# A change to a kernel

A Trainium2 kernel in Tile. Each change is traced through the code before it is run; then its result is given, and at the end why.

## The inputs

The reference program's inputs, by name, type and shape:

~~~text
L0_attn_x: float32 [8, 512, 256]
L0_attn_w_gate: float32 [256, 4]
L0_attn_w_q: float32 [256, 128]
L0_attn_w_k: float32 [4, 256, 128]
L0_attn_w_v: float32 [4, 256, 256]
L0_attn_w_gk1: float32 [4, 256, 16]
L0_attn_w_gk2: float32 [4, 16, 128]
L0_attn_b_gk: float32 [4, 128]
L0_attn_w_ks: float32 [256, 128]
L0_attn_w_vs: float32 [256, 256]
L0_attn_w_gk1s: float32 [256, 16]
L0_attn_w_gk2s: float32 [16, 128]
L0_attn_b_gks: float32 [128]
L0_attn_w_g: float32 [256, 256]
L0_attn_w_o: float32 [256, 256]
L0_attn_norm_w: float32 [64]
L0_ffn_Ws: float32 [256, 8]
L0_ffn_bs: float32 [8]
L0_ffn_W1: float32 [8, 256, 1024]
L0_ffn_b1: float32 [8, 1024]
L0_ffn_W2: float32 [8, 1024, 256]
L0_ffn_b2: float32 [8, 256]
~~~

## The kernel

This version passes the check below. Parts that the changes do not touch are left out, as marked.

~~~python
from contextlib import ExitStack
import concourse.bass as bass
import concourse.tile as tile
from concourse import mybir
from concourse._compat import with_exitstack
F32 = mybir.dt.float32
I32 = mybir.dt.int32
BF16 = mybir.dt.bfloat16
AF = mybir.ActivationFunctionType
ALU = mybir.AluOpType
AX = mybir.AxisListType
P = 128
B, S, D = 8, 512, 256
NC = S // P
# ... lines 15 to 17 left out
H, HK, HV = 4, 32, 64
DK, DV = H * HK, H * HV
M = 4
# ... lines 21 to 27 left out
CH = 64
# ... lines 29 to 35 left out
E, F = 8, 1024
K = N // E
NJ = K // P
NF = F // P
ROW = D + E
# ... lines 41 to 75 left out
def _constants():
# ... lines 77 to 79 left out
    c = {
# ... lines 81 to 95 left out
        "apart": np.tile((np.arange(S) % CH != 0)[None, :], (P, 1)),
# ... lines 97 to 144 left out
):
    nc = tc.nc
    PSUM = bass.MemoryType.PSUM
    out_rows = out.rearrange("b s d -> (b s) d")
# ... lines 149 to 156 left out
    def aux(name):
        return psum["mm"].tile([P, 512], F32, tag="aux", bufs=2, name=name)
    def acc_bank(name):
        return psum["acc"].tile([P, 512], F32, tag="acc", name=name)
    def two_banks(name):
        return psum["mm"].tile([P, 2, 512], F32, tag="pair", bufs=1, name=name)
# ... lines 163 to 165 left out
    keep = cpool.tile([P, CH], I32, name="keep")
# ... lines 167 to 170 left out
    ident, ones = C("ident"), C("ones")
    mhalf = cpool.tile([P, H * NC], F32, name="mhalf")
    nc.gpsimd.memset(mhalf, -0.5)
    rows = dpool.tile([N, ROW], F32, name="rows")
    rows_v = rows.rearrange("(n p) f -> p n f", p=P)
    prob = cpool.tile([P, 2, E, NT // 2], F32, name="prob")
    nc.scalar.preload_act_table_set("natural_log_exp_and_others")
# ... lines 178 to 190 stand in the diff
        return mv, inv_sqrt(pool, mv[:, :, 1], 1.0, n, f"ln_{name}")
    def normalised(src, dst, mv, r):
        for c in range(src.shape[1]):
            nc.vector.tensor_scalar(
                dst[:, c, 0:D], src[:, c, :], mv[:, c, 0:1], r[:, c : c + 1], ALU.subtract, ALU.mult
# ... lines 196 to 198 left out
    def transposed(dst, src, name, bank=aux):
        for k in range(2):
            tp = bank(f"tp_{name}_{k}")
            for c in range(NC):
                nc.tensor.transpose(tp[:, c * P : (c + 1) * P], src[:, c, k * P : (k + 1) * P], ident)
            if k == 0:
                nc.vector.tensor_copy(dst[:, k, :], tp)
            else:
                nc.scalar.copy(dst[:, k, :], tp)
    wp = ctx.enter_context(tc.tile_pool(name="wp", bufs=1))
    wg = wp.tile([P, 2, DV + M], F32, name="wg")
# ... lines 210 to 248 left out
    def gate_and_logits(bp, sp, up, b, xnT):
        gate = bp.tile([P, NC, DV], F32, tag="gate", name=f"gate_{b}")
# ... lines 251 to 264 left out
            ls = up.tile([P, NC // 2 * DV], F32, tag="sq", name=f"ls_{b}_{i}")
# ... lines 266 to 273 left out
    def routing(sp, b, lg):
# ... lines 275 to 282 left out
        ahead = sp.tile([P, NC, M, M], F32, tag="ahead", name=f"ahead_{b}")
        tie = sp.tile([P, NC, M, M], F32, tag="tie", name=f"tie_{b}")
# ... lines 285 to 320 left out
    def head_norms(sp, up, b, halves):
        ms = sp.tile([P, NC, H], F32, tag="ms", name=f"ms_{b}")
        for i in range(NC // 2):
            sq = up.tile([P, 2, DV], F32, tag="sq", name=f"sq_{b}_{i}")
# ... lines 325 to 332 left out
    def projected_out(up, b, xt, halves, gate, ri):
        for i in range(NC // 2):
            og = up.tile([P, 2, DV], F32, tag="og", name=f"og_{b}_{i}")
# ... lines 336 to 342 left out
            tp = aux(f"otp_{b}_{i}")
# ... lines 344 to 348 left out
            ot = up.tile([P, 4 * P], F32, tag="ot", name=f"ot_{b}_{i}")
# ... lines 350 to 363 left out
    def expert_inputs(bp, sp, b, xt):
        xr = bp.tile([P, NC, ROW], F32, tag="xn", name=f"xr_{b}")
# ... lines 366 to 368 left out
        rp = aux(f"rp_{b}")
# ... lines 370 to 378 left out
        re = sp.tile([P, NC, E], F32, tag="re", name=f"re_{b}")
# ... lines 380 to 385 left out
        rm = sp.tile([P, NC], F32, tag="rm", name=f"rm_{b}")
        nc.vector.tensor_reduce(rm, re, AX.X, ALU.max)
        nc.vector.tensor_tensor(re, re, rm.unsqueeze(2).to_broadcast([P, NC, E]), ALU.subtract)
        nc.scalar.activation(re, re, AF.Exp)
        nc.vector.tensor_reduce(rm, re, AX.X, ALU.add)
        nc.vector.reciprocal(rm, rm)
        nc.vector.tensor_tensor(xr[:, :, D:], re, rm.unsqueeze(2).to_broadcast([P, NC, E]), ALU.mult)
        lo = b * NC % (NT // 2)
        nc.vector.tensor_copy(prob[:, b * 2 // B, :, lo : lo + NC].rearrange("p e c -> p c e"), xr[:, :, D:])
        nc.sync.dma_start(out=rows_v[:, b * NC : (b + 1) * NC, :], in_=xr)
    def finish(bp, sp, up, b, xt, halves, gate):
        ri = head_norms(sp, up, b, halves)
        projected_out(up, b, xt, halves, gate, ri)
        expert_inputs(bp, sp, b, xt)
    NG = 1 + M // 2
    far = cpool.tile([P, B * NG * NCH], F32, name="far")
    squares = cpool.tile([P, 2 * NS + 1], F32, name="squares")
    def attention_by_chunks():
        with ExitStack() as actx:
            wc = actx.enter_context(tc.tile_pool(name="wc", bufs=1))
# ... lines 406 to 412 stand in the diff
            load(0)
            load_weights()
            at = wc.tile([P, NCH // 2, H, CH], F32, name="at")
            nc.gpsimd.memset(at, 0.0)
            vbuf = [wc.tile([P, NC, 2, DV], F32, name=f"vals{i}") for i in range(2)]
            for t in vbuf:
                for i in range(2):
                    nc.gpsimd.memset(t[(1 - i) * CH : (2 - i) * CH, :, i, :], 0.0)
# ... lines 421 to 428 stand in the diff
            nc.vector.tensor_scalar(row_of, C("token")[:, :NC], 1.0, None, ALU.add)
            wgk = wc.tile([P, 2, NS, DK], F32, name="wgk")
            def low_rank(m):
                tp = bank(f"w1t_{m}")
                for k in range(2):
                    nc.tensor.transpose(tp[:LOW, k * P : (k + 1) * P], wgk1[:, k, m, :], ident)
                w1t = up.tile([LOW, 2 * P], F32, tag="w1t", name=f"w1t_{m}")
                nc.vector.tensor_copy(w1t, tp[:LOW, : 2 * P])
# ... lines 437 to 446 left out
            def gathered(dst, table, ids):
                nc.gpsimd.indirect_dma_start(
                    out=dst, out_offset=None, in_=table, in_offset=bass.IndirectOffsetOnAxis(ap=ids, axis=0)
                )
            def turned(dst, src, name, pair=True):
                n = src.shape[1]
                both = two_banks(f"tp_{name}") if pair else None
                for k in range(2):
                    tp = both[:, k, :] if pair else aux(f"tp_{name}_{k}")
                    for c in range(n):
                        nc.tensor.transpose(tp[:, c * P : (c + 1) * P], src[:, c, k * P : (k + 1) * P], ident)
                    if not pair:
                        nc.scalar.copy(dst[:, k, :], tp[:, : n * P])
                if pair:
                    nc.scalar.copy(dst, both[:, :, : n * P])
            def a_moments(b):
                state[b]["of_a"] = moments(sp, state[b]["x"], f"a{b}")
            def a_rows(b):
                q = state[b]
                q["xn"] = bp.tile([P, NC, D], F32, tag="xn", name=f"xn_{b}")
                normalised(q["x"], q["xn"], *q["of_a"])
                q["xrows"] = dpool.tile([1 + S, D], F32, name=f"xrows_{b}")
                nc.sync.dma_start(out=q["xrows"][0:1, :], in_=zero)
                nc.sync.dma_start(out=q["xrows"][1:, :].rearrange("(c p) d -> p c d", p=P), in_=q["xn"])
                q["yrows"] = dpool.tile([1 + M * CAP, DV], F32, name=f"yrows_{b}")
                nc.sync.dma_start(out=q["yrows"][0:1, :], in_=zero)
            def a_turned(b, pair=True):
                q = state[b]
                q["xT"] = bp.tile([P, 2, S], F32, tag="xT", bufs=4, name=f"xnT_{b}")
# ... lines 476 to 482 stand in the diff
                        nc.tensor.matmul(
                            gp[:, : DV + M],
                            lhsT=q["xT"][:, k, c * P : (c + 1) * P],
# ... lines 486 to 489 left out
                    nc.scalar.copy(q["gate"][:, c, :], gp[:, : DV + M])
            def silu_log(b, i):
                q = state[b]
                ls = q["ls", i] = up.tile([P, NC // 2, DV], F32, tag="sq", name=f"ls_{b}_{i}")
                nc.scalar.activation(ls, q["gate"][:, 2 * i : 2 * i + 2, :DV], AF.Abs)
                nc.scalar.activation(ls, ls, AF.Exp, scale=-1.0)
                nc.scalar.activation(ls, ls, AF.Ln, bias=1.0)
            def silu_sum(b, i):
                q = state[b]
                ls = q["ls", i]
                nc.vector.scalar_tensor_tensor(ls, q["gate"][:, 2 * i : 2 * i + 2, :DV], 0.0, ls, ALU.min, ALU.subtract)
            def silu_exp(b, i):
                nc.scalar.activation(state[b]["ls", i], state[b]["ls", i], AF.Exp)
            def silu(b, i):
                q = state[b]
                gf = q["gate"][:, 2 * i : 2 * i + 2, :DV]
                nc.vector.tensor_tensor(gf, gf, q["ls", i], ALU.mult)
            def chosen(b):
                q = state[b]
                lg_in = q["gate"][:, :, DV:]
                mx = sp.tile([P, NC], F32, tag="mx", name=f"mx_{b}")
                nc.vector.tensor_reduce(mx, lg_in, AX.X, ALU.max)
                lg = sp.tile([P, NC, M], F32, tag="lg", name=f"lg_{b}")
                nc.vector.tensor_tensor(lg, lg_in, mx.unsqueeze(2).to_broadcast([P, NC, M]), ALU.subtract)
                nc.vector.tensor_scalar(lg, lg, LN_TINY, None, ALU.max)
                q["ex"] = sp.tile([P, NC, M], F32, tag="ex", name=f"ex_{b}")
# ... lines 516 to 523 stand in the diff
                nc.vector.tensor_tensor(
                    tie.rearrange("p c m j -> p c (m j)"), tie.rearrange("p c m j -> p c (m j)"), lower, ALU.mult
                )
                nc.vector.tensor_tensor(ahead, ahead, tie, ALU.add)
                sel = q["sel"] = sp.tile([P, NC, M], F32, tag="sel", name=f"sel_{b}")
                nc.vector.tensor_reduce(sel, ahead, AX.X, ALU.add)
# ... lines 530 to 534 left out
            def counted(b):
                q = state[b]
# ... lines 537 to 616 left out
            def kept_tokens(b, *pairs):
                q = state[b]
                for n in pairs:
                    if n % 2 == 0:
                        q["xc", n // 2] = bp.tile([P, NC, D], F32, tag="xc", name=f"xc_{b}_{n // 2}")
                    src = bp.tile([P, 2], I32, tag="src", bufs=4, name=f"src_{b}_{n}")
# ... lines 623 to 625 left out
            def output_places(b):
                q = state[b]
# ... lines 628 to 631 left out
                nc.vector.tensor_reduce(tot, rw, AX.X, ALU.add)
                nc.vector.reciprocal(tot, tot)
                nc.vector.tensor_tensor(rw, rw, tot.unsqueeze(2).to_broadcast([P, NC, M]), ALU.mult)
                nc.vector.tensor_tensor(rw, rw, kept, ALU.mult)
                at_row = sp.tile([P, NC, M], F32, tag="at_row", name=f"at_row_{b}")
                nc.vector.tensor_tensor(
                    at_row, kept, C("first_row").unsqueeze(1).to_broadcast([P, NC, M]), ALU.mult
                )
                nc.vector.tensor_tensor(at_row, at_row, minus, ALU.subtract)
                two = sp.tile([P, 2, NC], F32, tag="two", bufs=3, name=f"two_{b}")
                nc.vector.tensor_reduce(two[:, 0, :], at_row, AX.X, ALU.max)
                nc.vector.tensor_reduce(two[:, 1, :], at_row, AX.X, ALU.add)
                nc.vector.tensor_tensor(two[:, 1, :], two[:, 1, :], two[:, 0, :], ALU.subtract)
                q["two"] = two
                wts = q["wts"] = bp.tile([P, 2, NC], F32, tag="wts", name=f"wts_{b}")
                nc.vector.tensor_tensor(
                    at_row, at_row, two[:, 0, :].unsqueeze(2).to_broadcast([P, NC, M]), ALU.is_equal
                )
                nc.vector.tensor_tensor(at_row, at_row, rw, ALU.mult)
                nc.vector.tensor_reduce(wts[:, 0, :], at_row, AX.X, ALU.add)
                nc.vector.tensor_reduce(wts[:, 1, :], rw, AX.X, ALU.add)
                nc.vector.tensor_tensor(wts[:, 1, :], wts[:, 1, :], wts[:, 0, :], ALU.subtract)
            def outputs_of(b, *tiles):
                q = state[b]
                for c in tiles:
                    y = q["y", c] = bp.tile([P, 2, DV], F32, tag="y", bufs=NC, name=f"y_{b}_{c}")
                    dst = bp.tile([P, 2], I32, tag="dst", bufs=4, name=f"dst_{b}_{c}")
                    nc.vector.tensor_copy(dst, q["two"][:, :, c])
                    for i in range(2):
                        gathered(y[:, i, :], q["yrows"], dst[:, i : i + 1])
            HALVES = range(NC // 2)
            def combined(b, halves=HALVES):
                q = state[b]
                for j in halves:
                    for c in (2 * j, 2 * j + 1):
                        o = q["o"][:, c, :]
                        for i in range(2):
                            nc.vector.scalar_tensor_tensor(
                                o, q["y", c][:, i, :], q["wts"][:, i, c : c + 1], o, ALU.mult, ALU.add
                            )
# ... lines 672 to 677 stand in the diff
                    ms = sp.tile([P, 2 * H], F32, tag="ms", name=f"ms_{b}_{j}")
                    nc.vector.tensor_reduce(ms, q["sq", j].rearrange("p c (h v) -> p (c h) v", h=H), AX.X, ALU.add)
                    q["ri", j] = inv_sqrt(sp, ms, 1.0 / HV, 2 * H, f"o{b}_{j}")
            def o_gated(b, halves=HALVES):
                q = state[b]
                for j in halves:
                    og = q["og", j] = up.tile([P, 2, DV], F32, tag="og", name=f"og_{b}_{j}")
                    nc.vector.tensor_tensor(
                        og.rearrange("p c (h v) -> p (c h) v", h=H),
                        q["o"][:, 2 * j : 2 * j + 2, :].rearrange("p c (h v) -> p (c h) v", h=H),
                        q["ri", j].unsqueeze(2).to_broadcast([P, 2 * H, HV]),
                        ALU.mult,
                    )
# ... lines 691 to 706 stand in the diff
                    yp = q["yp", j] = aux(f"yp_{b}_{j}")
                    for i in range(2):
                        for k in range(2):
                            n = 2 * i + k
                            nc.tensor.matmul(
                                yp[:, i * D : (i + 1) * D],
                                lhsT=q["ot"][:, j, n * P : (n + 1) * P],
# ... lines 714 to 717 left out
            def residual(b, halves=HALVES):
                q = state[b]
# ... lines 720 to 722 left out
                cs = slice(2 * halves[0], 2 * halves[-1] + 2)
                nc.sync.dma_start(out=out[b].rearrange("(c p) d -> p c d", p=P)[:, cs, :], in_=q["x"][:, cs, :])
            def f_moments(b, halves=HALVES):
                for j in halves:
                    state[b]["of_f", j] = moments(sp, state[b]["x"][:, 2 * j : 2 * j + 2, :], f"f{b}_{j}")
            def f_rows(b, halves=HALVES):
                q = state[b]
                if halves[0] == 0:
                    q["xr"] = bp.tile([P, NC, ROW], F32, tag="xn", name=f"xr_{b}")
                for j in halves:
                    cs = slice(2 * j, 2 * j + 2)
                    normalised(q["x"][:, cs, :], q["xr"][:, cs, :], *q["of_f", j])
            def f_turned(b, halves=HALVES):
                q = state[b]
                if halves[0] == 0:
                    q["xrT"] = bp.tile([P, 2, S], F32, tag="xrT", bufs=1, name=f"xrT_{b}")
                cs = slice(2 * halves[0], 2 * halves[-1] + 2)
# ... lines 740 to 746 stand in the diff
                            rp[:, c * E : (c + 1) * E],
                            lhsT=q["xrT"][:, k, c * P : (c + 1) * P],
                            rhs=wsel[:, k, :],
                            start=(k == 0),
                            stop=(k == 1),
                        )
# ... lines 753 to 773 stand in the diff
                lo = b * NC % (NT // 2) + c0
                nc.vector.tensor_copy(prob[:, b * 2 // B, :, lo : lo + n].rearrange("p e c -> p c e"), xr[:, :, D:])
                nc.sync.dma_start(out=rows_v[:, b * NC + c0 : b * NC + c0 + n, :], in_=xr)
# ... lines 777 to 791 stand in the diff
                    for m, ts in [(M, slice(0, S))] if same else self.mems:
                        for k in range(2):
                            nc.tensor.matmul(
                                pp[:, ts], lhsT=w(k, m), rhs=self.xT[:, k, ts], start=(k == 0), stop=(k == 1)
                            )
                    return pp
                def tokens(self):
                    u = self.u
                    if self.gi == 0:
                        return
                    self.xT = bp.tile([P, 2, S], F32, tag="xT", bufs=4, name=f"xcT_{u}")
                    turned(self.xT, state[self.b]["xc", self.gi - 1], f"c{u}", False)
                def gates(self):
                    u = self.u
                    if self.gi == 0:
                        self.xT = state[self.b]["xT"]
                    zp = self.projected(lambda k, m: wgk[:, k, m, :], "zp", False)
                    self.az = az = up.tile([P, S], F32, tag="az", bufs=1, name=f"az_{u}")
                    self.rz = rz = up.tile([P, S], F32, tag="rz", bufs=1, name=f"rz_{u}")
# ... lines 811 to 816 left out
                def values(self):
                    self.vals = vbuf[self.i % 2]
                    for i in range(NC // 2):
# ... lines 820 to 831 left out
                        for j in range(2):
                            js = slice(j * CH, (j + 1) * CH)
                            nc.scalar.copy(
                                self.vals[js, 2 * i : 2 * i + 2, j, :], vp[js, :].rearrange("p (c f) -> p c f", c=2)
                            )
                def decays(self):
                    u, b, gi = self.u, self.b, self.gi
                    gs, rz = self.az, self.rz
                    nc.vector.tensor_tensor(rz, rz, gs, ALU.add)
                    nc.vector.tensor_tensor_scan(gs, C("apart"), rz, 0.0, ALU.mult, ALU.add)
                    g3 = gs.rearrange("p (c t) -> p c t", t=CH)
                    mid = up.tile([P, NCH], F32, tag="mid", name=f"mid_{u}")
                    nc.vector.tensor_copy(mid, g3[:, :, CH // 2 - 1])
                    nc.vector.tensor_tensor(g3, g3, mid.unsqueeze(2).to_broadcast([P, NCH, CH]), ALU.subtract)
                    self.ka = up.tile([P, S], F32, tag="ka", bufs=1, name=f"ka_{u}")
                    nc.scalar.activation(self.ka, gs, AF.Exp, scale=1.0 / GATE_NORM)
                    self.qa = up.tile([P, S], F32, tag="qa", name=f"qa_{u}")
                    nc.scalar.activation(self.qa, gs, AF.Exp, scale=-1.0 / GATE_NORM)
                    lo = (b * NG + gi) * NCH
                    nc.vector.tensor_tensor(far[:, lo : lo + NCH], mid, g3[:, :, CH - 1], ALU.max)
                    self.wm = wms[gi]
                    step = up.tile([P, NCH], F32, tag="step", name=f"step_{u}")
                    nc.vector.tensor_tensor(step[:, : NCH - 1], g3[:, : NCH - 1, CH - 1], mid[:, 1:], ALU.add)
                    r = len(self.runs)
                    used = NCH // r - 1
                    nc.scalar.activation(
                        self.wm.rearrange("p v (r c) -> p v r c", r=r)[:, :, :, :used],
                        step.rearrange("p (r c) -> p r c", r=r)[:, :, :used].unsqueeze(1).to_broadcast([P, HV, r, used]),
# ... lines 860 to 867 left out
                def heads_apart(self):
                    self.qh = qh = up.tile([P, 2, S], F32, tag="qh", name=f"qh_{self.u}")
                    for i in range(2):
                        nc.scalar.activation(qh[:, i, :], self.qa, AF.Copy, scale=C("odd")[:, i : i + 1])
                def scores(self):
                    u, ka = self.u, self.ka
                    pair = two_banks(f"sc_{u}")
                    sc = [pair[:, g, :].rearrange("p (n h t) -> p n h t", h=2, t=CH) for g in range(2)]
                    half = CH // 2
                    for c in range(NCH):
                        i, p = c % 2, c // 2
                        for r in range(2):
                            lo = c * CH + r * half
                            js = slice(i * CH + r * half, i * CH + (r + 1) * half)
# ... lines 882 to 895 left out
                def turned_keys(self):
                    tp = bank(f"ktp_{self.u}")
# ... lines 898 to 901 left out
                def direct(self):
                    self.op = [acc_bank(f"op_{self.u}_{g}").rearrange("p (n f) -> p n f", f=P) for g in range(2)]
                    for i in range(2):
                        for c in range(NCH):
                            p, js = c // 2, slice(c % 2 * CH, (c % 2 + 1) * CH)
                            for g in range(2):
                                h = 2 * g + i
                                nc.tensor.matmul(
# ... lines 910 to 914 left out
                                    skip_group_check=True,
                                )
                def states(self):
# ... lines 918 to 920 left out
                    for p in range(NC):
                        for h in range(H):
                            hs = slice(h * HK, (h + 1) * HK)
                            nc.tensor.matmul(
                                kvs[hs, 2 * p : 2 * p + 2, :],
                                lhsT=kn[:, p * P + h * HK : p * P + (h + 1) * HK],
                                rhs=vals[:, p, :, h * HV : (h + 1) * HV],
# ... lines 928 to 930 left out
                    us = up.tile([P, HV, NCH], F32, tag="us", bufs=1, name=f"us_{u}")
                    nc.vector.tensor_tensor_scan(
                        us.rearrange("p v c -> p (v c)"),
                        kv,
                        self.wm.rearrange("p v c -> p (v c)"),
# ... lines 936 to 939 left out
                    self.st = up.tile([P, NCH, 2, HV], F32, tag="st", bufs=1, name=f"st_{u}")
                    for i in range(2):
                        nc.scalar.activation(
                            self.st[:, :, i, :], us.rearrange("p v c -> p c v"), AF.Copy, scale=C("odd")[:, i : i + 1]
# ... lines 944 to 949 stand in the diff
                            nc.tensor.matmul(
                                self.op[g][self.half(g, c), c // 2, :],
                                lhsT=self.qa[hs, c * CH : (c + 1) * CH],
                                rhs=self.st[hs, c - 1].rearrange("p i v -> p (i v)"),
                                start=False,
# ... lines 955 to 960 stand in the diff
                        nc.vector.tensor_copy(og[i * CH : (i + 1) * CH, :, P:], self.op[1][self.half(1, i)])
                    if gi == 0:
                        state[b]["o"] = og
                        return
                    nc.sync.dma_start(
                        out=state[b]["yrows"][1 + (gi - 1) * S : 1 + gi * S, :].rearrange("(n p) f -> p n f", p=P), in_=og
                    )
            def weight_square(n):
                w = wq if n == 2 * NS else (wk, wv)[n % 2][:, :, n // 2, :]
                size = 2 * (DV if n % 2 and n < 2 * NS else DK)
# ... lines 971 to 977 stand in the diff
            def put(i, slot, rank, fn, *args):
                slots.setdefault((i, slot), []).append((rank, fn, args))
# ... lines 980 to 995 stand in the diff
                put(i - 2, "A", 1, counted, b)
                put(i - 2, "V", 0, placed, b)
                put(i - 2, "D", 0, who_product, b)
                put(i - 2, "S", 0, own_rows, b)
                put(i - 2, "Y", 0, spread_product, b)
                put(i - 2, "W", 1, kept_rows, b)
                put(i - 2, "W", 1, kept_tokens, b, 0)
                put(i - 2, "W", 6, kept_tokens, b, 1)
                put(i - 1, "V", 3, kept_tokens, b, 2)
                put(i - 1, "W", 0, kept_tokens, b, 3)
                put(i - 2, "W", 5, output_places, b)
                for n in range(2):
                    put(NG * b - 2, "X", 2, silu_log, b, n)
# ... lines 1009 to 1033 stand in the diff
                if i > 0:
                    if n:
                        n.gates()
                    run(i, "A")
# ... lines 1038 to 1040 left out
                    run(i, "V")
                g.scores()
                g.turned_keys()
                if i > 0:
                    run(i, "B")
                    if n:
                        n.decays()
                    run(i, "X")
                g.direct()
                run(i, "D")
                g.states()
                run(i, "S")
# ... lines 1053 to 1093 left out
            a_moments(1)
            a_rows(1)
            output_places(0)
            b1p = bank("b1p")
            nc.tensor.transpose(b1p[:, : E * NF], b1r, ident[: E * NF, : E * NF])
            nc.vector.tensor_copy(b1s, b1p[:, : E * NF])
            for i in range(2):
                silu_log(0, i)
                silu_sum(0, i)
                silu_exp(0, i)
                silu(0, i)
            in_turn(groups[0])
# ... lines 1106 to 1119 stand in the diff
            bp = actx.enter_context(tc.tile_pool(name="bpb", bufs=2))
            sp = actx.enter_context(tc.tile_pool(name="spb", bufs=2))
            up = actx.enter_context(tc.tile_pool(name="upb", bufs=1))
            xp = actx.enter_context(tc.tile_pool(name="xpb", bufs=3))
            xs = {0: load_x(xp, 0)}
# ... lines 1125 to 1130 left out
            more = wb_.tile([P, P + DV], F32, name="more")
# ... lines 1132 to 1136 left out
            at = [wb_.tile([P, H, P], F32, name=f"atb{i}") for i in range(n_at)]
            qbd = [wb_.tile([P, H, S], F32, name=f"qbd{i}") for i in range(n_q)]
            low_t = [wb_.tile([ONE_ROW + 1, S], F32, name=f"low_t{i}") for i in range(2)]
# ... lines 1140 to 1144 left out
            for b in range(B):
# ... lines 1146 to 1152 left out
                gate, lg = gate_and_logits(bp, sp, up, b, xnT)
# ... lines 1154 to 1190 left out
                for m in range(NS):
# ... lines 1192 to 1269 left out
                    tp = bank(f"ktp_{u}")
# ... lines 1271 to 1274 left out
                    state = [None]
# ... lines 1276 to 1286 left out
                    for c in range(NC):
                        cs = slice(c * P, (c + 1) * P)
# ... lines 1289 to 1292 left out
                        for l, size in enumerate(BLOCKS):
                            n, half = P // size, size // 2
# ... lines 1295 to 1304 left out
                        for l, size in enumerate(BLOCKS):
                            n, half = P // size, size // 2
# ... lines 1307 to 1332 left out
                        for h in range(H):
                            nc.tensor.matmul(
# ... lines 1335 to 1339 left out
                                skip_group_check=True,
                            )
                        if c > 0:
                            nc.tensor.matmul(
# ... lines 1344 to 1348 left out
                                skip_group_check=True,
                            )
                finish(bp, sp, up, b, xt, op, gate)
    def experts(way, beside=None):
        with ExitStack() as ectx:
            tk = ectx.enter_context(tc.tile_pool(name=f"tk{way}", bufs=1))
# ... lines 1355 to 1379 left out
            nc.vector.tensor_copy(same, C("same"))
# ... lines 1381 to 1430 left out
            one = ones[:, 0:1].to_broadcast([P, 2 * P])
# ... lines 1432 to 1482 left out
            idx = tk.tile([P, E * NJ], I32, name=f"idx{way}")
# ... lines 1484 to 1486 left out
            def find_tokens(e):
# ... lines 1488 to 1503 left out
                nc.vector.tensor_scalar(num[:, :, 1, :], oa, C("token")[:, 0:1], None, ALU.mult)
                who = found[e] = bank(f"who_{e}{way}")
                for n in range(NT):
                    j = n % 4
                    nc.tensor.matmul(
# ... lines 1509 to 1513 left out
                        skip_group_check=True,
                    )
            def found_tokens(e):
# ... lines 1517 to 1527 left out
                part = fp.tile([P, 2, NJ], F32, tag="part", name=f"part_{e}{way}")
                nc.vector.tensor_reduce(part, pick.rearrange("p k (u i) -> p k i u", u=4), AX.X, ALU.add)
                nc.vector.scalar_tensor_tensor(
                    idx[:, e * NJ : (e + 1) * NJ], part[:, 0, :], float(P), part[:, 1, :], ALU.mult, ALU.add
                )
            def gather(e, behind=None):
                xg = fp.tile([P, NJ, ROW], F32, tag="xg", name=f"xg_{e}{way}")
                for j in range(NJ):
                    i = e * NJ + j
                    ins = nc.gpsimd.indirect_dma_start(
                        out=xg[:, j, :],
                        out_offset=None,
                        in_=rows,
                        in_offset=bass.IndirectOffsetOnAxis(ap=idx[:, i : i + 1], axis=0),
                    ).ins
# ... lines 1543 to 1548 stand in the diff
                for k in range(2):
                    tp = bank(f"tp_e{e}_{k}{way}")
                    for j in range(NJ):
                        nc.tensor.transpose(
                            tp[:, j * P : (j + 1) * P], xgs[e][:, j, k * P : (k + 1) * P], ident
                        )
                    ins = (nc.vector.tensor_copy if k == 0 else nc.scalar.copy)(xgTs[e][:, k, :], tp).ins
                return ins
            digits(slice(0, 1))
# ... lines 1558 to 1560 left out
            digits(slice(1, E))
# ... lines 1562 to 1564 left out
            for e in range(E):
                if e + 2 < E:
                    weights[e + 2] = load_expert(e + 2)
                if e > 0 and e + 1 < E:
# ... lines 1569 to 1581 left out
                if e + 2 < E:
                    find_tokens(e + 2)
                for j in range(NJ):
                    if j == 1 and e + 2 < E:
                        found_tokens(e + 2)
                    if j == 2 and e + 1 < E:
                        turned_tokens(e + 1)
                    yp = aux(f"eyp_{e}_{j}{way}")
                    for f in range(NF):
                        nc.tensor.matmul(
                            yp[:, :D],
                            lhsT=hT[:, f, j * P : (j + 1) * P],
                            rhs=w2[:, f, :],
                            start=(f == 0),
                            stop=(f == NF - 1),
                        )
# ... lines 1598 to 1611 stand in the diff
        nc.vector.tensor_reduce(bad[:, 0:1], far, AX.X, ALU.max)
        nc.vector.tensor_scalar(bad[:, 0:1], bad[:, 0:1], REACH * GATE_NORM, None, ALU.is_gt)
        nc.vector.tensor_reduce(bad[:, 1:2], squares, AX.X, ALU.add)
        n_bad = bank("n_bad")
# ... lines 1616 to 1618 left out
    with ExitStack() as pctx:
        psum_pools(pctx, "", 2)
        attention_by_chunks()
        experts("", first_way_failed)
    n = nc.values_load(bad_i[0:1, 0:1], min_val=0, max_val=P + 1)
    with tc.If(n > 0), ExitStack() as pctx:
        psum_pools(pctx, "_2", 4)
        attention_by_blocks()
        experts("_2")
# ... lines 1628 to 1673 left out
~~~

## The check

Each version is built for the chip and then run in the instruction-level simulator with its race detector on. The run must end, and the outputs must be finite and agree with the reference within bounds. A version can fail by a data race, a semaphore race, a deadlock, NaN or inf, wrong values, a read of memory that it has not written, or a refusal by the build. The simulator fills memory that was never written with NaN and refuses most reads of bytes that still belong to an earlier tile. Tile gives a tile its slot at its first write; tiles of one tag take their slots in the order in which the code first writes them, while other ready work may be reordered; a deadlock over slots is found when the kernel is built. The race detector takes semaphore waits and drains, with what follows from them, as order. Queue order serves between TensorE's matmuls and transposes, except in the row-tile case below; on another engine it does not order a compute instruction's write after an earlier compute instruction's read, whatever the distance. It also counts as data races, when nothing orders them, two engines on one PSUM bank and 32-partition quadrant, reads included; two matmuls from different row tiles of one tiling mode into one bank and quadrant; and two Pool instructions in which different Q7 cores both read or both write the same 16 partitions, the cores being counted from each operand's start partition. A wait on an engine's compute instruction covers its earlier compute instructions. Most reads of SBUF or PSUM bytes last written under another tensor's name are refused, padding included.

## Change 1, to the kernel above

~~~diff
--- before.py
+++ after.py
@@ -178,13 +178,13 @@
     def inv_sqrt(pool, sums, scale, n, name):
         v = pool.tile([P, n], F32, tag="isq_v", name=f"isq_v_{name}")
         nc.vector.tensor_scalar(v, sums, scale, EPS, ALU.mult, ALU.add)
-        r = pool.tile([P, n], F32, tag="isq_r", name=f"isq_r_{name}")
+        r = pool.tile([P, n], F32, tag="isq_r", bufs=4, name=f"isq_r_{name}")
         nc.gpsimd.tensor_tensor(r, v, mhalf[:, :n], ALU.pow)
         return r
     def moments(pool, src, name):
         n = src.shape[1]
         st = pool.tile([P, n, 6], F32, tag="ln_st", name=f"ln_st_{name}")
-        mv = pool.tile([P, n, 2], F32, tag="ln_mv", name=f"ln_mv_{name}")
+        mv = pool.tile([P, n, 2], F32, tag="ln_mv", bufs=4, name=f"ln_mv_{name}")
         for c in range(n):
             nc.vector.bn_stats(st[:, c, :], src[:, c, :])
             nc.vector.bn_aggr(mv[:, c, :], st[:, c, :])
@@ -406,7 +406,7 @@
             bp = actx.enter_context(tc.tile_pool(name="bp", bufs=2))
             sp = actx.enter_context(tc.tile_pool(name="sp", bufs=2))
             up = actx.enter_context(tc.tile_pool(name="up", bufs=2))
-            xp = actx.enter_context(tc.tile_pool(name="xp", bufs=4))
+            xp = actx.enter_context(tc.tile_pool(name="xp", bufs=5))
             state = [{} for _ in range(B)]
             def load(b):
                 state[b]["x"] = load_x(xp, b)
@@ -421,8 +421,7 @@
             wms = [wc.tile([P, HV, NCH], F32, name=f"wm{i}") for i in range(NG)]
             for t in wms:
                 nc.gpsimd.memset(t, 0.0)
-            zero = wc.tile([1, D], F32, name="zero")
-            nc.gpsimd.memset(zero, 0.0)
+            zero = vbuf[0][CH : CH + 1, 0, 0, :]
             nbgk = wc.tile([P, NS], F32, name="nbgk")
             nc.vector.tensor_scalar(nbgk, bgk, -1.0, None, ALU.mult)
             row_of = wc.tile([P, NC], F32, name="row_of")
@@ -476,7 +475,7 @@
                 turned(q["xT"], q["xn"], f"a{b}", pair)
             def gate_products(b):
                 q = state[b]
-                q["gate"] = bp.tile([P, NC, DV + M], F32, tag="gate", bufs=3, name=f"gate_{b}")
+                q["gate"] = bp.tile([P, NC, DV + M], F32, tag="gate", bufs=4, name=f"gate_{b}")
                 for c in range(NC):
                     gp = aux(f"gp_{b}_{c}")
                     for k in range(2):
@@ -516,8 +515,8 @@
                 nc.scalar.activation(q["ex"], lg, AF.Exp)
                 other = lg.unsqueeze(2).to_broadcast([P, NC, M, M])
                 own = lg.unsqueeze(3).to_broadcast([P, NC, M, M])
-                ahead = sp.tile([P, NC, M, M], F32, tag="ahead", name=f"ahead_{b}")
-                tie = sp.tile([P, NC, M, M], F32, tag="tie", name=f"tie_{b}")
+                ahead = sp.tile([P, NC, M, M], F32, tag="ahead", bufs=1, name=f"ahead_{b}")
+                tie = sp.tile([P, NC, M, M], F32, tag="tie", bufs=1, name=f"tie_{b}")
                 nc.vector.tensor_tensor(ahead, other, own, ALU.is_gt)
                 nc.vector.tensor_tensor(tie, other, own, ALU.is_equal)
                 lower = C("lower").unsqueeze(1).to_broadcast([P, NC, M * M])
@@ -672,6 +671,34 @@
                     sq = q["sq", j] = up.tile([P, 2, DV], F32, tag="sq", name=f"sq_{b}_{j}")
                     half = q["o"][:, 2 * j : 2 * j + 2, :]
                     nc.gpsimd.tensor_tensor(sq, half, half, ALU.mult)
+            def y_sums(b, *tiles):
+                q = state[b]
+                if tiles[0] == 0:
+                    q["ysum"] = bp.tile([P, NC, DV], F32, tag="o_s", name=f"ysum_{b}")
+                for c in tiles:
+                    y = q["y", c]
+                    nc.vector.tensor_scalar(y[:, 0, :], y[:, 0, :], q["wts"][:, 0, c : c + 1], None, ALU.mult)
+                    nc.vector.scalar_tensor_tensor(
+                        q["ysum"][:, c, :], y[:, 1, :], q["wts"][:, 1, c : c + 1], y[:, 0, :], ALU.mult, ALU.add
+                    )
+            def squares_and_gates(b, halves=HALVES):
+                q = state[b]
+                for j in halves:
+                    cs = slice(2 * j, 2 * j + 2)
+                    q["sq", j] = up.tile([P, 2, DV], F32, tag="sq", name=f"sq_{b}_{j}")
+                    q["og", j] = up.tile([P, 2, DV], F32, tag="og", name=f"og_{b}_{j}")
+                    for g in range(2):
+                        fs = slice(g * P, (g + 1) * P)
+                        half = q["op"][g][:, cs, :]
+                        nc.scalar.activation(q["sq", j][:, :, fs], half, AF.Square)
+                        nc.vector.tensor_tensor(q["og", j][:, :, fs], half, q["gate"][:, cs, fs], ALU.mult)
+            def o_scaled(b, halves=HALVES):
+                q = state[b]
+                for j in halves:
+                    og = q["og", j].rearrange("p c (h v) -> p (c h) v", h=H)
+                    nc.vector.tensor_tensor(
+                        og, og, q["ri", j].unsqueeze(2).to_broadcast([P, 2 * H, HV]), ALU.mult
+                    )
             def o_norms(b, halves=HALVES):
                 q = state[b]
                 for j in halves:
@@ -691,16 +718,20 @@
                     nc.vector.tensor_tensor(og, og, q["gate"][:, 2 * j : 2 * j + 2, :DV], ALU.mult)
             def o_turned(b, halves=HALVES):
                 q = state[b]
-                both = two_banks(f"otp_{b}_{halves[0]}")
+                apart = b >= B - 2
                 if halves[0] == 0:
                     q["ot"] = up.tile([P, 2, 4 * P], F32, tag="ot", bufs=1, name=f"ot_{b}")
+                both = None if apart else two_banks(f"otp_{b}")
                 for j in halves:
+                    tp = aux(f"otp_{b}_{j}") if apart else both[:, j, :]
                     for n in range(4):
                         nc.tensor.transpose(
-                            both[:, j, n * P : (n + 1) * P], q["og", j][:, n // 2, n % 2 * P : (n % 2 + 1) * P], ident
+                            tp[:, n * P : (n + 1) * P], q["og", j][:, n // 2, n % 2 * P : (n % 2 + 1) * P], ident
                         )
-                js = slice(halves[0], halves[-1] + 1)
-                nc.scalar.copy(q["ot"][:, js, :], both[:, js, :])
+                    if apart:
+                        nc.scalar.copy(q["ot"][:, j, :], tp)
+                if not apart:
+                    nc.scalar.copy(q["ot"], both)
             def o_projected(b, halves=HALVES):
                 q = state[b]
                 for j in halves:
@@ -740,7 +771,7 @@
                 turned(q["xrT"][:, :, cs.start * P : cs.stop * P], q["xr"][:, cs, :], f"f{b}_{halves[0]}")
             def f_logits(b, halves=HALVES):
                 q = state[b]
-                rp = q["rp"] = aux(f"rp_{b}_{halves[0]}")
+                rp = q["rp", halves[0]] = aux(f"rp_{b}_{halves[0]}")
                 for c in range(2 * halves[0], 2 * halves[-1] + 2):
                     for k in range(2):
                         nc.tensor.matmul(
@@ -753,21 +784,21 @@
             def f_exps(b, halves=HALVES):
                 q = state[b]
                 c0, n = 2 * halves[0], 2 * len(halves)
-                re = q["re"] = sp.tile([P, n, E], F32, tag="re", name=f"re_{b}_{c0}")
+                re = q["re", halves[0]] = sp.tile([P, n, E], F32, tag="re", name=f"re_{b}_{c0}")
                 nc.vector.tensor_tensor(
                     re,
-                    q["rp"][:, c0 * E : (c0 + n) * E].rearrange("p (c e) -> p c e", c=n),
+                    q["rp", halves[0]][:, c0 * E : (c0 + n) * E].rearrange("p (c e) -> p c e", c=n),
                     bsel.unsqueeze(1).to_broadcast([P, n, E]),
                     ALU.add,
                 )
-                rm = q["rm"] = sp.tile([P, n], F32, tag="rm", name=f"rm_{b}_{c0}")
+                rm = q["rm", halves[0]] = sp.tile([P, n], F32, tag="rm", name=f"rm_{b}_{c0}")
                 nc.vector.tensor_reduce(rm, re, AX.X, ALU.max)
                 nc.vector.tensor_tensor(re, re, rm.unsqueeze(2).to_broadcast([P, n, E]), ALU.subtract)
                 nc.scalar.activation(re, re, AF.Exp)
             def f_shares(b, halves=HALVES):
                 q = state[b]
                 c0, n = 2 * halves[0], 2 * len(halves)
-                re, rm, xr = q["re"], q["rm"], q["xr"][:, c0 : c0 + n, :]
+                re, rm, xr = q["re", halves[0]], q["rm", halves[0]], q["xr"][:, c0 : c0 + n, :]
                 nc.vector.tensor_reduce(rm, re, AX.X, ALU.add)
                 nc.vector.reciprocal(rm, rm)
                 nc.vector.tensor_tensor(xr[:, :, D:], re, rm.unsqueeze(2).to_broadcast([P, n, E]), ALU.mult)
@@ -777,15 +808,15 @@
             class Group:
                 def __init__(self, i, b, gi):
                     self.i, self.b, self.gi = i, b, gi
+                    self.sums = gi == 0 and b >= B - 2
                     self.u = f"{b}_{gi}"
                     if gi == 0:
                         self.mems, self.runs = [(M, slice(0, S))], [range(NCH)]
                     else:
                         self.mems = [(2 * gi - 2 + i, slice(i * CAP, (i + 1) * CAP)) for i in range(2)]
                         self.runs = [range(i * NCH // 2, (i + 1) * NCH // 2) for i in range(2)]
-                @staticmethod
-                def half(g, c):
-                    i = c % 2 if g == 0 else 1 - c % 2
+                def half(self, g, c):
+                    i = c % 2 if g == 0 or self.sums else 1 - c % 2
                     return slice(i * CH, (i + 1) * CH)
                 def projected(self, w, name, same):
                     pp = bank(f"{name}_{self.u}")
@@ -944,6 +975,16 @@
                         )
                 def carried(self):
                     u, b, gi = self.u, self.b, self.gi
+                    if self.sums:
+                        for g in range(2):
+                            nc.tensor.matmul(
+                                self.op[g],
+                                lhsT=ident,
+                                rhs=state[b]["ysum"][:, :, g * P : (g + 1) * P],
+                                start=False,
+                                stop=False,
+                                skip_group_check=True,
+                            )
                     for c in (c for run in self.runs for c in run[1:]):
                         for g in range(2):
                             hs = slice(g * P // 2, (g + 1) * P // 2)
@@ -955,6 +996,9 @@
                                 stop=True,
                                 skip_group_check=True,
                             )
+                    if self.sums:
+                        state[b]["op"] = self.op
+                        return
                     og = bp.tile([P, NC, DV], F32, tag="o_s" if gi == 0 else "o_m", name=f"o_{u}")
                     nc.scalar.copy(og[:, :, :P], self.op[0])
                     for i in range(2):
@@ -971,7 +1015,8 @@
                 sq = up.tile([P, 2 * DV], F32, tag="og", name=f"wsq_{n}")
                 sqv = sq[:, :size].rearrange("p (k f) -> p k f", k=2)
                 nc.scalar.activation(sqv, w, AF.Square, accum_out=squares[:, n : n + 1])
-            kinds = [(b, gi) for b in range(B - 1) for gi in range(NG)] + [(B - 1, gi) for gi in (1, 2, 0)]
+            kinds = [(b, gi) for b in range(B - 2) for gi in range(NG)]
+            kinds += [(b, gi) for b in (B - 2, B - 1) for gi in (1, 2)] + [(B - 2, 0), (B - 1, 0)]
             groups = [Group(i, *kind) for i, kind in enumerate(kinds)]
             n_groups = len(groups)
             slots = {}
@@ -980,16 +1025,18 @@
             def run(i, slot):
                 for _, fn, args in sorted(slots.pop((i, slot), []), key=lambda w: w[0]):
                     fn(*args)
+            def at_group(b, gi):
+                return kinds.index((b, gi))
             for g in groups[2:]:
                 put(g.i - 2, "B", 0, g.tokens)
             for n in range(2 * NS + 1):
                 put(n + 1, "X", 9, weight_square, n)
             for b in range(1, B):
-                i = NG * b - (b == B - 1)
+                i = at_group(b, 1) - 1
                 if b > 1:
-                    put(NG * b - 6, "W", 1, load, b)
-                    put(NG * b - 5, "W", 4, a_moments, b)
-                    put(NG * b - 5, "W", 9, a_rows, b)
+                    put(i - 6, "W", 1, load, b)
+                    put(i - 5, "W", 4, a_moments, b)
+                    put(i - 5, "W", 9, a_rows, b)
                 put(i - 3, "A", 0, a_turned, b, b < B - 1)
                 put(i - 3, "B", 1, gate_products, b)
                 put(i - 3, "W", 2, chosen, b)
@@ -1009,25 +1056,41 @@
                     put(NG * b - 2, "W", 7, silu_sum, b, n)
                     put(NG * b - 1, "X", 2, silu_exp, b, n)
                     put(NG * b - 1, "W", 1, silu, b, n)
-            for b in range(B - 1):
-                i = NG * b + 2
+            for b in range(B):
+                i = at_group(b, 2)
                 put(i, "W", 8, outputs_of, b, 0)
                 put(i + 1, "V", 3, outputs_of, b, 1)
                 put(i + 1, "X", 0, outputs_of, b, 2)
                 put(i + 1, "Y", 1, outputs_of, b, 3)
-                put(i + 1, "W", 4, combined, b)
-                put(i + 2, "V", 1, o_norms, b)
-                put(i + 2, "W", 2, o_gated, b)
-                put(i + 3, "A", 1, o_turned, b)
-                put(i + 3, "B", 2, o_projected, b)
-                put(i + 3, "W", 2, residual, b)
-                put(i + 3, "W", 3, f_moments, b)
-                put(i + 4, "W", 0, f_rows, b)
-                put(i + 5, "A", 0, f_turned, b)
-                put(i + 5, "B", 2, f_logits, b)
-                put(i + 5, "W", 0, f_exps, b)
-                put(i + 5, "W", 3, f_shares, b)
-            put(n_groups - 2, "W", 9, outputs_of, B - 1, *range(NC))
+                if b < B - 2:
+                    put(i + 1, "W", 4, combined, b)
+                    put(i + 2, "V", 1, o_norms, b)
+                    put(i + 2, "W", 2, o_gated, b)
+                    put(i + 3, "A", 1, o_turned, b)
+                    put(i + 3, "B", 2, o_projected, b)
+                    put(i + 3, "X" if b == B - 4 else "W", 2, residual, b)
+                    put(i + 3, "W", 3, f_moments, b)
+                    put(i + 4, "W", 0, f_rows, b)
+                    put(i + 5, "A", 0, f_turned, b)
+                    put(i + 5, "B", 2, f_logits, b)
+                    put(i + 5, "W", 0, f_exps, b)
+                    put(i + 5, "W", 3, f_shares, b)
+            b, i = B - 2, at_group(B - 2, 0)
+            put(i - 1, "W", 5, y_sums, b, 0, 1)
+            put(i, "V", 0, y_sums, b, 2, 3)
+            put(i, "W", 1, squares_and_gates, b)
+            put(i, "W", 2, o_norms, b)
+            put(i + 1, "V", 0, y_sums, B - 1, 0, 1)
+            put(i + 1, "B", 0, o_scaled, b)
+            put(i + 1, "D", 0, y_sums, B - 1, 2, 3)
+            put(i + 1, "S", 0, o_turned, b)
+            put(i + 1, "Y", 0, o_projected, b)
+            put(i + 1, "Y", 1, residual, b)
+            put(i + 1, "Y", 2, f_moments, b)
+            for n, work in enumerate((f_rows, f_turned, f_logits, f_exps, f_shares)):
+                put(i + 1, "W", 1 + n, work, b)
+            for n in HALVES:
+                put(i + 1, "W", 0, squares_and_gates, B - 1, range(n, n + 1))
             def in_turn(g):
                 i = g.i
                 n = groups[i + 1] if i + 1 < n_groups else None
@@ -1106,14 +1169,13 @@
             with tc.manual_schedule():
                 for g in groups[1:]:
                     in_turn(g)
-            for i, slot in sorted(slots):
-                run(i, slot)
-            for work in (combined, o_norms, o_gated, o_turned, o_projected, residual, f_moments, f_rows, f_turned):
-                for j in HALVES:
-                    work(B - 1, range(j, j + 1))
-            for j in HALVES:
-                for work in (f_logits, f_exps, f_shares):
-                    work(B - 1, range(j, j + 1))
+                assert not slots
+                for work in (
+                    o_norms, o_scaled, o_turned, o_projected, residual,
+                    f_moments, f_rows, f_turned, f_logits, f_exps, f_shares,
+                ):
+                    for j in HALVES:
+                        work(B - 1, range(j, j + 1))
     def attention_by_blocks():
         with ExitStack() as actx:
             wb_ = actx.enter_context(tc.tile_pool(name="wb", bufs=1))
@@ -1543,6 +1605,22 @@
                     if behind is not None:
                         tc.add_manual_dep(ins, behind.name, mybir.DependencyInfo(mybir.DependencyClass.Sync, mybir.DependencyReason.DATA), reason="not beside the first expert's begin")
                 return xg
+            added = {}
+            def add_to_tokens(e, j, y):
+                i = e * NJ + j
+                ins = nc.gpsimd.indirect_dma_start(
+                    out=out_rows,
+                    out_offset=bass.IndirectOffsetOnAxis(ap=idx[:, i : i + 1], axis=0),
+                    in_=y,
+                    in_offset=None,
+                    compute_op=ALU.add,
+                ).ins
+                for k in range(j):
+                    tc.declare_no_dep(ins, added[e, k], reason="tokens of one expert differ")
+                for k in range(NJ):
+                    if e > 0:
+                        tc.add_manual_dep(ins, added[e - 1, k].name, mybir.DependencyInfo(mybir.DependencyClass.Sync, mybir.DependencyReason.DATA), reason="a token may have both experts")
+                added[e, j] = ins
             xgs, xgTs = {}, {}
             def turned_tokens(e):
                 xgTs[e] = fp.tile([P, 2, K], F32, tag="xgT", name=f"xgT_{e}{way}")
@@ -1598,14 +1676,7 @@
                     y = yo.tile([P, D], F32, tag="y", name=f"y_{e}_{j}{way}")
                     nc.vector.tensor_tensor(y, yp[:, :D], b2s[:, e, :], ALU.add)
                     nc.vector.tensor_scalar(y, y, xg[:, j, D + e : D + e + 1], None, ALU.mult)
-                    i = e * NJ + j
-                    nc.gpsimd.indirect_dma_start(
-                        out=out_rows,
-                        out_offset=bass.IndirectOffsetOnAxis(ap=idx[:, i : i + 1], axis=0),
-                        in_=y,
-                        in_offset=None,
-                        compute_op=ALU.add,
-                    )
+                    add_to_tokens(e, j, y)
     bad = cpool.tile([P, 2], F32, name="bad")
     bad_i = cpool.tile([P, 1], I32, name="bad_i")
     def first_way_failed():
~~~

### Trace

**Step 1. Hunks in order.**
- `inv_sqrt`, `moments`: tags `isq_r` and `ln_mv` go to 4 slots.
- Pool `xp`: 4 to 5 slots.
- `zero` becomes a slice of `vbuf[0]`.
- `gate`: 3 to 4 slots.
- `ahead`, `tie`: 1 slot each.
- New `y_sums` (tag `o_s`), `squares_and_gates` (tags `sq`, `og`, PSUM `acc`) and `o_scaled`.
- `o_turned`: `aux` banks for b >= 6, else `pair`.
- `rp`, `re`, `rm` are keyed by half.
- `Group.sums`; `half` depends on it; `carried` gains an identity matmul into `op[g]` and an early return.
- `kinds` is reordered and slot indices come from `at_group`.
- The tail moves into `manual_schedule`, with `assert not slots`.
- `experts`: scatter-adds with declared dependencies.

**Step 2. `zero`.** Is the slice zero, and does it stay so? For i = 0 the fill is `t[(1 - i) * CH : (2 - i) * CH, :, i, :]`, which is partitions 64 to 127 at index 0. `values` writes `self.vals[js, ..., j, :]`, so index 0 receives partitions 0 to 63 only. Partition 64, index 0 keeps its zeros, and its DV = 256 elements equal D. The memset line closes this.

**Step 3. Group numbers.** B = 8, NG = 3. Batches 0 to 5 take groups 0 to 17. Then (6,1)=18, (6,2)=19, (7,1)=20, (7,2)=21, (6,0)=22, (7,0)=23. In the placing loop `i = at_group(b, 1) - 1` gives 12 for b=4, 15 for b=5, 17 for b=6, 19 for b=7. Previously b=6 had 18 and b=7 had 20. Batches 5, 6 and 7 are now two groups apart instead of three, so each tag with a long life has to be recounted.

**Step 4. `gate`, `x`, `xn`.** `gate_7` is made at 16 B. `gate_3` was last read by `o_gated(3)` at 13 W, so gates 4, 5, 6 and 7 live together: four slots, four tiles. `load(7)` comes at 13 W1; `x_2` ends with `f_rows(2)` at 12 W0, leaving x 3 to 7 in five slots. `xn_7` at 14 W9 follows the end of `xr_2` (13 W3) and of `xn_6` (14 A). These three fit.

**Step 5. `xT`, four slots.** `xnT_6` (14 A) now lives to group 22 and `xnT_7` (16 A) to group 23. At 16 B, `tokens` of group 18 needs a slot beside these two and the tile of group 17. The tile of group 16 must be finished by then. Its keys and queries are needed by `g.scores()`, printed before `run(i, "B")`, and no values call stands between `run(i, "B")` and `g.direct()`. Four live, which fits.

**Step 6. `y`, `o_s`, `sq`, `og`.** `y_sums(6, 0, 1)` at 21 W5 frees two `y` slots before `outputs_of(7, 0)` at 21 W8. `y_sums(6, 2, 3)` at 22 V0 frees the others before 22 X0. `ysum_6` and `ysum_7` fill the two `o_s` slots after `o_5` ended at 19 W2. `sq` for batch 6 ends at 22 W2, and `og` for batch 6 at 23 S0, ahead of batch 7's pair at 23 W0.

**Step 7. `two`, three slots.** It is written by `output_places(b)` at (i-2, W5) and last read by `outputs_of(b, 3)` at (i+3, Y1). Batch 5: 13 to 18. Batch 6: 15 to 20. Batch 7: 17 to 22. At 17 W5 the three tiles 5, 6 and 7 are live, exactly the stated `bufs=3`.

**Step 8. `wts`.** The same function makes `wts = q["wts"] = bp.tile([P, 2, NC], F32, tag="wts", ...)` with no `bufs`, and `bp` is `tile_pool(name="bp", bufs=2)`. Two slots. Lifetimes:
- `wts_4`: written 10 W5, last read by `combined(4)`, `put(i + 1, "W", 4, combined, b)` with at_group(4,2)=14, so 15 W4.
- `wts_5`: written 13 W5, last read by `combined(5)` with at_group(5,2)=17, so 18 W4.
- `wts_6`: written 15 W5; batch 6 has no `combined`; its readers are `y_sums` at 21 W5 and 22 V0.
- `wts_7`: written `put(i - 2, "W", 5, output_places, b)` with i=19, so 17 W5.

At 15 W5, `wts_4` was finished one rank earlier, and 5 and 6 fit. At 17 W5, `wts_5` is unread until 18 W4 and `wts_6` until 21 and 22. Both slots are held when `nc.vector.tensor_reduce(wts[:, 0, :], at_row, ...)` makes the first write of `wts_7`.

Could a reader be moved ahead? These groups run under `with tc.manual_schedule():`, which by its name keeps the written order. `combined(5)` is VectorE work written a whole group after that write. VectorE takes its queue strictly first in, first out, as the Trainium skill's PSUM page states, so the write would wait for a release behind it in its own queue. The old numbers gave `wts_7` at 18 W5, one rank after `combined(5)` at 18 W4, which just fitted. The shift by one group removes that fit. The finding is a cycle over slots.

**Step 9. PSUM in `carried`.** For a sums group `half(1, c)` is c % 2, so `direct` row tile 0 writes partitions 0 to 63 and tile 64 writes 64 to 127, in separate quadrants. The later `carried` matmuls wait for `st`, which follows the `states` matmuls queued after `direct`. The identity matmul uses all 128 rows, a different tiling mode, and adds onto elements that `direct` covered; its start flags are left out.

**Step 10. Reads of `op`.** ScalarE `Square` and the VectorE product read one bank. The bank tracking within a tensor serializes the two engines. The product has one PSUM input, which is legal.

**Step 11. Tail.** `re_7_0` and `re_7_2` use two slots, the two `rp` banks use the two `aux` slots, and the four `isq_r` tiles fit four slots. The slots printed for new work lie at groups up to 23, so `assert not slots` has no visible offender; the handling of group 0 is left out.

**Step 12. Scatter-adds.** `declare_no_dep` covers the tiles of one expert, whose tokens differ, and each call waits on all four of the preceding expert. No fault is visible; the token indices rest on left-out lines.

**Step 13. Weighing.** The `wts` cycle is fixed by printed lines: two slots, three lives that overlap at 17 W5, in a fixed order. It would be met at build, before any simulated hazard. The remaining doubt is whether the manual schedule lets `combined(5)` move forward. The forecast is a deadlock over the slots of `wts`.

Verdict before the run: it deadlocks (chance of passing: 6 in 100).

### Result

The version deadlocked.

~~~text
DeadlockException: Deadlock detected!
Tile wts_7_5509 (needed by I-5512, InstTensorReduce from kernel.py::650) is waiting for a slot of tag 'wts' of pool 'bp' (bufs=2); all of that tag's slots are held by wts_5_4286, wts_6_4904.
If the tiles on a line above must be live at the same time, raise bufs= for their tag or give some of them another tag.
  line 1741, in kernel: with _tile.TileContext(nc) as tc:
~~~

## Trying a fix

Step 8 found this fault: `wts_7` waits at its first write, the `tensor_reduce` of `wts[:, 0, :]`, while `wts_5` and `wts_6` hold both slots of tag `wts` in pool `bp` (`bufs=2`). Three lives overlap, so the repair must supply a third slot.

~~~diff
--- before.py
+++ after.py
@@ -643,5 +643,5 @@
                 nc.vector.tensor_tensor(two[:, 1, :], two[:, 1, :], two[:, 0, :], ALU.subtract)
                 q["two"] = two
-                wts = q["wts"] = bp.tile([P, 2, NC], F32, tag="wts", name=f"wts_{b}")
+                wts = q["wts"] = bp.tile([P, 2, NC], F32, tag="wts", bufs=3, name=f"wts_{b}")
                 nc.vector.tensor_tensor(
                     at_row, at_row, two[:, 0, :].unsqueeze(2).to_broadcast([P, NC, M]), ALU.is_equal
~~~

At 17 W5 only `wts_5`, `wts_6` and `wts_7` are live, since `wts_4` ended at 15 W4; three slots suffice. The extra slot holds eight fp32 values, 32 bytes per partition. The printed counts of `two`, `gate`, `y`, `xn`, `sq` and `og` also fit. What remains is a second fault the deadlock hid: an order of PSUM accesses, or the scatter-adds whose dependencies are declared by hand. A pass is more likely than not. Chance of passing: 77 in 100.

The patched version gave wrong values.

~~~text
output 0 (8, 512, 256): relative error 2.271e-02 (under 2e-2 is asked for); farthest at (6, 84, 209): 1.513071060180664 for 0.700140118598938
~~~

### A second try, on top of the first

The first fault is gone: the version now builds and runs, and another fault that the deadlock hid shows. Output 0 has relative error 2.271e-02, farthest at (6, 84, 209), a token in chunk 1 of batch 6. The reordered `kinds` makes groups 22 and 23 (6,0) and (7,0), both with `gi` 0. `decays` takes `self.wm = wms[gi]`, so they share `wms[0]`. In group 22's turn `n.decays()` rewrites it for batch 7 before `g.states()` scans it for batch 6, whose carried chunks then get batch 7's decays. Tile keeps that written order, so no race shows. A repair can give (7,0) another tile. `wms[1]` was last read by group 20; seven written columns cover its inner zero, and column 7 stays zero.

~~~diff
--- before.py
+++ after.py
@@ -881,5 +881,5 @@
                     lo = (b * NG + gi) * NCH
                     nc.vector.tensor_tensor(far[:, lo : lo + NCH], mid, g3[:, :, CH - 1], ALU.max)
-                    self.wm = wms[gi]
+                    self.wm = wms[1 if gi == 0 and b == B - 1 else gi]
                     step = up.tile([P, NCH], F32, tag="step", name=f"step_{u}")
                     nc.vector.tensor_tensor(step[:, : NCH - 1], g3[:, : NCH - 1, CH - 1], mid[:, 1:], ALU.add)
~~~

Neighbouring groups now always hold different `wms` tiles: group 22 keeps `wms[0]`, group 21 uses `wms[2]`, and `wms[1]` is free after group 20. No later group needs its inner zero, and no space is added. `vbuf` alternates by group number, so it has no such clash. The left-out lines likely reach the decays only through `self.wm`. A second value error in batches 6 or 7 is the remaining risk, and a small one. Chance of passing: 90 in 100.

The patched version passed the check.

The pass confirms both patches: the third `wts` slot ends the deadlock, and the separate `wms` tile brings the values within bounds. Together they cure the two faults and give up no part of the change. The first try is too strict in that the repair must supply a third slot: placing `output_places(7)` after `combined(5)`, as the old numbers did, would also end this overlap. The second fault was neither of the two kinds that the first try named. The guess that left-out lines use only `self.wm` met no objection. The scatter-add hunk, which no run tested alone, is not proven; nor was the patched version run on a chip.

## Why change 1 failed

A tag needs as many slots as it has tiles alive at once, as the message itself says; under `tc.manual_schedule()` a first write cannot wait for a reader placed later on the same engine. Before the change `wts_7` was made at 18 W5, one rank after `combined(5)`, with `wts_6` in the other slot.

The second fault follows another rule: a buffer picked by `gi` alone, as in `wms[gi]`, is private only while neighbouring groups differ in `gi`, because `in_turn` prepares the next group before the present one has read its own. The earlier `kinds` never put two groups of one `gi` side by side, and that protected the line. Tile orders accesses to one tile as the code writes them, so an overwrite that the code places too early is obeyed and shows only in the values.

On a chip. The build stops while the instructions are being ordered, so no program exists and nothing reaches a chip.

The trace in hindsight. Step 8 decided the deadlock, and its slots recount correctly.

Step 3 is false in "Batches 5, 6 and 7 are now two groups apart instead of three": the old numbers were 15, 18 and 20, so batches 6 and 7 were already two apart; only 5 to 6 shrank from three to two. The same step lists (6,0)=22 and (7,0)=23, but no step followed that pair to `wms[gi]`, which brought the wrong values of the second run.

The first result settles the doubt in step 13: `combined(5)` was not moved ahead of the write. Step 5 leans on unprinted lines before `run(i, "V")`, and step 9 on left-out operands of `direct`. The patched version ran through these and through steps 10 to 12, and the check found nothing against them.

To carry over. When a hand-ordered pipeline is re-spaced or a tile's last reader moves later, recount for every tag, including those the diff does not touch, how many tiles lie between first write and last read, and compare with `bufs`, the pool's default included. When its order changes, look also for buffers picked by an index that neighbours may now share.
